# A change to a kernel

A Trainium2 kernel in Tile for eight cores. Each change is traced through the code before it is run; then its result is given, and at the end why.

## The inputs

From the reference program:

~~~python
kernel_name = 'mk_decoder_preln_d1_seqx_r8_2ffd64'
~~~

The reference program's inputs, by name, type and shape, before any split over the cores:

~~~text
x: bfloat16 [8, 256, 128]
ctx_1024: bfloat16 [8, 512, 128]
L0_attn_Wq: bfloat16 [128, 128]
L0_attn_Wk: bfloat16 [128, 128]
L0_attn_Wv: bfloat16 [128, 128]
L0_attn_bias_table: bfloat16 [255, 16]
L0_attn_ln_gamma: bfloat16 [128]
L0_attn_ln_beta: bfloat16 [128]
L0_xattn_ln_m_g: bfloat16 [128]
L0_xattn_ln_m_b: bfloat16 [128]
L0_xattn_ln_l_g: bfloat16 [128]
L0_xattn_ln_l_b: bfloat16 [128]
L0_xattn_Wq: bfloat16 [128, 1024]
L0_xattn_Wkv: bfloat16 [128, 2048]
L0_xattn_Wout: bfloat16 [1024, 128]
L0_ffn_Wg: bfloat16 [8, 128]
L0_ffn_W1: bfloat16 [8, 128, 512]
L0_ffn_W2: bfloat16 [8, 256, 128]
~~~

## The kernel

This version passes the check below.

~~~python
import concourse.bass as bass
from concourse import mybir
F32 = mybir.dt.float32
F16 = mybir.dt.float16
BF16 = mybir.dt.bfloat16
U32 = mybir.dt.uint32
ALU = mybir.AluOpType
ACT = mybir.ActivationFunctionType
AX = mybir.AxisListType
EPS = 1e-5
CAP = 640
QS = 0.125 ** 0.5
def input_shard_spec():
    return {
        "x": (("core_a", "core_b", "hbm"), None, None),
        "ctx_1024": (("core_a", "core_b", "hbm"), None, None),
    }
def kernel(tc, ins, outs):
    nc = tc.nc
    x_d, c_d, out = ins["x"], ins["ctx_1024"], outs[0]
    from contextlib import ExitStack
    with ExitStack() as es:
        sb = es.enter_context(tc.sbuf_pool(name="sb", bufs=1))
        wk = es.enter_context(tc.sbuf_pool(name="wk", bufs=2))
        hp = es.enter_context(tc.sbuf_pool(name="hp", bufs=8))
        dr = es.enter_context(tc.tile_pool(name="dr", bufs=1, space=bass.MemoryType.DRAM))
        pss = es.enter_context(tc.psum_pool(name="pss", bufs=2))
        psv = es.enter_context(tc.psum_pool(name="psv", bufs=3))
        psa = es.enter_context(tc.psum_pool(name="psa", bufs=1))
        def sc_tile():
            return pss.tile([128, 1024], F32, name="sc")
        def ms_tile(shape, dt=F32):
            return psv.tile(shape, dt, name="pv")
        def pv_tile(shape, dt=F32):
            return psv.tile(shape, dt, name="pv")
        order = es.enter_context(ExitStack())
        order.enter_context(tc.manual_schedule())
        bt = ins["L0_attn_bias_table"]
        ext = dr.tile([255, 16], BF16, name="ext")
        nc.scalar.dma_start(out=ext[0:127, :], in_=bt[128:255, :])
        nc.scalar.dma_start(out=ext[127:255, :], in_=bt[254:255, :].to_broadcast([128, 16]))
        nc.scalar.preload_act_table_set("natural_log_exp_and_others")
        pid = nc.vector.partition_id()
        warm = sb.tile([128, 256], BF16, name="warm")
        idf = sb.tile([128, 128], F32, name="idf")
        hm = sb.tile([128, 16], F32, name="hm")
        ones_b = sb.tile([128, 128], BF16, name="ones_b")
        tri = sb.tile([128, 128], BF16, name="tri")
        ramp = sb.tile([128, 16], F32, name="ramp")
        iot = sb.tile([128, 8], F32, name="iot")
        idh = sb.tile([128, 128], F16, name="idh")
        idb = sb.tile([128, 128], BF16, name="idb")
        mhalf = sb.tile([128, 1], F32, name="mhalf")
        va = sb.tile([128, 2, 16, 9], F16, name="va")
        v2 = sb.tile([128, 6, 16, 65], F16, name="v2")
        q2 = sb.tile([128, 2, 8, 128], F16, name="q2")
        epst = sb.tile([128, 2], F32, name="epst")
        rows = {}
        nc.vector.memset(warm[:], 0.0)
        nc.gpsimd.memset(hm[:], 1.0)
        nc.gpsimd.affine_select(out=hm[:], in_=hm[:], compare_op=ALU.is_ge, fill=0.0, base=0,
                                pattern=[[-8, 16]], channel_multiplier=1)
        nc.gpsimd.affine_select(out=hm[:], in_=hm[:], compare_op=ALU.is_ge, fill=0.0, base=7,
                                pattern=[[8, 16]], channel_multiplier=-1)
        nc.gpsimd.memset(idf[:], 1.0)
        nc.gpsimd.affine_select(out=idf[:], in_=idf[:], compare_op=ALU.is_equal, fill=0.0, base=0,
                                pattern=[[-1, 128]], channel_multiplier=1)
        nc.gpsimd.memset(va[:, :, :, 8:9], 1.0)
        nc.gpsimd.memset(v2[:, :, :, 64:65], 1.0)
        nc.gpsimd.memset(mhalf[:], -0.5)
        nc.gpsimd.memset(ones_b[:], 1.0)
        nc.vector.memset(epst[:, 0:1], EPS)
        x = sb.tile([128, 2, 128], BF16, name="x")
        nc.sync.dma_start(out=x[:], in_=x_d.rearrange("o (n p) d -> p (o n) d", p=128))
        w1 = sb.tile([128, 3, 128], BF16, name="w1")
        for k, nm in enumerate(("Wq", "Wk", "Wv")):
            nc.sync.dma_start(out=w1[:, k, :], in_=ins["L0_attn_" + nm][:, :])
        c = sb.tile([128, 4, 128], BF16, name="c")
        nc.sync.dma_start(out=c[:], in_=c_d.rearrange("o (p n) d -> p (o n) d", p=128))
        tb1 = sb.tile([128, 128, 16], BF16, name="tb1")
        tb0 = sb.tile([128, 128, 16], BF16, name="tb0")
        a1 = bt[:, :]
        nc.sync.dma_start(out=tb1[:], in_=bass.AP(a1.tensor, a1.offset, [[16, 128], [16, 128], [1, 16]]))
        aff = sb.tile([4, 128], BF16, name="aff")
        for k, nm in enumerate(("m_g", "m_b", "l_g", "l_b")):
            nc.sync.dma_start(out=aff[k:k + 1, :], in_=ins["L0_xattn_ln_" + nm].rearrange("(o d) -> o d", o=1))
        a0 = ext[:, :]
        nc.sync.dma_start(out=tb0[:], in_=bass.AP(a0.tensor, a0.offset, [[16, 128], [16, 128], [1, 16]]))
        cbc = sb.tile([128, 16], BF16, name="cbc")
        nc.sync.dma_start(out=cbc[:], in_=bt[254:255, :].to_broadcast([128, 16]))
        for nm in ("L0_attn_ln_gamma", "L0_attn_ln_beta"):
            rows[nm] = sb.tile([128, 128], BF16, name="bc" + nm)
            nc.sync.dma_start(out=rows[nm][:],
                              in_=ins[nm].rearrange("(o d) -> o d", o=1).to_broadcast([128, 128]))
        wkv = sb.tile([128, 2048], BF16, name="wkv")
        nc.sync.dma_start(out=wkv[:], in_=ins["L0_xattn_Wkv"][:, :])
        wq2 = sb.tile([128, 1024], BF16, name="wq2")
        nc.sync.dma_start(out=wq2[:], in_=ins["L0_xattn_Wq"][:, :])
        wg = sb.tile([8, 128], BF16, name="wg")
        nc.sync.dma_start(out=wg[:], in_=ins["L0_ffn_Wg"][:, :])
        wout = sb.tile([128, 8, 128], BF16, name="wout")
        nc.sync.dma_start(out=wout[:], in_=ins["L0_xattn_Wout"].rearrange("(c p) d -> p c d", p=128))
        fw1 = sb.tile([128, 8, 512], BF16, name="fw1")
        nc.sync.dma_start(out=fw1[:], in_=ins["L0_ffn_W1"].rearrange("e d f -> d e f"))
        fw2 = sb.tile([128, 8, 2, 128], BF16, name="fw2")
        nc.sync.dma_start(out=fw2[:], in_=ins["L0_ffn_W2"].rearrange("e (c p) d -> p e c d", p=128))
        gam, bet = rows["L0_attn_ln_gamma"], rows["L0_attn_ln_beta"]
        def ln_stats(srcs, tag):
            n = len(srcs)
            st = wk.tile([128, n, 6], F32, name="st" + tag)
            mv = wk.tile([128, n, 2], F32, name="mv" + tag)
            for t in range(n):
                nc.vector.bn_stats(st[:, t, :], srcs[t])
            for t in range(n):
                nc.vector.bn_aggr(mv[:, t, :], st[:, t, :])
            lv = wk.tile([128, n], F32, name="lv" + tag)
            rs = wk.tile([128, n], F32, name="rs" + tag)
            nc.scalar.activation(lv[:], mv[:, :, 1], ACT.Ln, bias=epst[:, 0:1])
            nc.scalar.activation(rs[:], lv[:], ACT.Exp, scale=-0.5)
            return mv, rs
        def ln_stats_pow(src, tag, second=False):
            st = wk.tile([128, 6], F32, name="st" + tag)
            mv = wk.tile([128, 1, 2], F32, name="mv" + tag)
            nc.vector.bn_stats(st[:], src)
            nc.vector.bn_aggr(mv[:, 0, :], st[:])
            ve = wk.tile([128, 1], F32, name="ve" + tag)
            if second:
                nc.vector.tensor_scalar(ve[:], mv[:, 0, 1:2], 1.0 + EPS, EPS * EPS, ALU.mult, ALU.add)
            else:
                nc.vector.tensor_scalar(ve[:], mv[:, 0, 1:2], EPS, None, ALU.add)
            rs = wk.tile([128, 1], F32, name="rs" + tag)
            nc.gpsimd.tensor_tensor(rs[:], ve[:], mhalf[:], op=ALU.pow)
            return mv, rs
        def ln_apply(eng, dst, src, mv, rs, t):
            eng.tensor_scalar(dst, src, mv[:, t, 0:1], rs[:, t:t + 1], ALU.subtract, ALU.mult)
        wp = pv_tile([128, 256])
        def warm_into(p, n):
            for _ in range(n):
                nc.tensor.matmul(p[:, 0:256], warm[:, 0:128], warm[:], start=True, stop=True)
        def warm_ms(n):
            warm_into(ms_tile([128, 256]), n)
        def warm_up(n):
            for _ in range(n):
                nc.tensor.matmul(wp[:], warm[:, 0:128], warm[:], start=True, stop=True)
        warm_up(13)
        m4 = sb.tile([128, 4], F32, name="m4")
        mask = sb.tile([128, 4, 128], F16, name="mask")
        nc.vector.tensor_reduce(m4[:], hm[:].rearrange("p (g j) -> p j g", j=4), axis=AX.X, op=ALU.add)
        nc.vector.tensor_copy(mask[:], m4[:].unsqueeze(2).to_broadcast([128, 4, 128]))
        idb_p = ms_tile([128, 3, 128], BF16)
        mv, rs = ln_stats([x[:, 0, :], x[:, 1, :]], "x")
        nc.vector.tensor_copy(idb[:], idf[:])
        h = sb.tile([128, 2, 128], F32, name="h")
        for t in range(2):
            ln_apply(nc.vector, h[:, t, :], x[:, t, :], mv, rs, t)
        for k in range(3):
            nc.tensor.transpose(idb_p[:, k, :], w1[:, k, :], idb[:])
        wT = sb.tile([128, 3, 128], BF16, name="wT")
        nc.scalar.copy(wT[:], idb_p[:])
        hT_p = pv_tile([128, 2, 128])
        for t in range(2):
            nc.tensor.transpose(hT_p[:, t, :], h[:, t, :], idf[:])
        warm_up(2)
        stc = sb.tile([128, 4, 6], F32, name="stc")
        mvc = sb.tile([128, 4, 2], F32, name="mvc")
        lvc = sb.tile([128, 4], F32, name="lvc")
        rsc = sb.tile([128, 4], F32, name="rsc")
        nc.vector.bn_stats(stc[:, 0, :], c[:, 0, :])
        hTh = sb.tile([128, 256], F16, name="hTh")
        hTr = sb.tile([128, 2, 128], F16, name="hTr")
        hTl = sb.tile([128, 2, 128], F16, name="hTl")
        nc.vector.tensor_copy(hTh[:], hT_p[:].rearrange("p a b -> p (a b)"))
        qk_p = ms_tile([128, 2, 256])
        for k in range(2):
            nc.tensor.matmul(qk_p[:, k, :], wT[:, k, :], hTh[:], start=True, stop=True)
        warm_up(4)
        nc.vector.bn_stats(stc[:, 1, :], c[:, 1, :])
        q1 = sb.tile([128, 2, 128], F16, name="q1")
        k1 = sb.tile([128, 256], F16, name="k1")
        nc.vector.tensor_copy(q1[:].rearrange("p a b -> p (a b)"), qk_p[:, 0, :])
        nc.scalar.copy(k1[:], qk_p[:, 1, :])
        nc.scalar.copy(hTr[:], hT_p[:, :, ::-1])
        qbd = sb.tile([128, 2, 4, 128], F16, name="qbd")
        pt1 = {}
        def s1_mask(it):
            nc.vector.tensor_tensor(qbd[:, it], q1[:, it, :].unsqueeze(1).to_broadcast([128, 4, 128]), mask[:], op=ALU.mult)
        def s1_scores(it, gp, jt):
            s = sc_tile()
            for k in range(2):
                rows_ = slice(64 * gp + 32 * k, 64 * gp + 32 * k + 32)
                nc.tensor.matmul(s[:, k * 512:(k + 1) * 512], k1[rows_, jt * 128:(jt + 1) * 128],
                                 qbd[rows_, it].rearrange("p a b -> p (a b)"), start=True, stop=True)
            pt = sb.tile([128, 8, 128], F16, name="pt1_%d%d%d" % (it, gp, jt))
            nc.scalar.activation(pt[:].rearrange("p a c -> p (a c)"), s[:], ACT.Exp, scale=128 ** -0.5)
            pt1[it, gp, jt] = pt
        vr = sb.tile([128, 2, 2, 16, 8], F16, name="vr")
        def values():
            p = ms_tile([128, 2, 128])
            for t in range(2):
                nc.tensor.matmul(p[:, t, :], hTh[:, t * 128:(t + 1) * 128], wT[:, 2, :], start=True, stop=True)
            p2_ = pv_tile([128, 2, 128])
            for t in range(2):
                nc.tensor.matmul(p2_[:, t, :], hTr[:, t, :], wT[:, 2, :], start=True, stop=False)
                nc.tensor.matmul(p2_[:, t, :], hTl[:, t, :], wT[:, 2, :], start=False, stop=True)
            vp = p2_[:].rearrange("p t (h c) -> p t h c", c=8)
            nc.vector.tensor_copy(vr[:, :, 0], vp)
            for t in range(2):
                nc.vector.bn_aggr(mvc[:, t, :], stc[:, t, :])
            nc.vector.tensor_tensor(vr[:, :, 1], vp, vr[:, :, 0], op=ALU.subtract)
            for t in range(2, 4):
                nc.vector.bn_aggr(mvc[:, t, :], stc[:, t, :])
            nc.vector.tensor_copy(va[:, :, :, 0:8], p[:].rearrange("p t (h c) -> p t h c", c=8))
        cz = sb.tile([128, 4, 128], F32, name="cz")
        kvT = sb.tile([128, 768], F16, name="kvT")
        affT = sb.tile([128, 4], F32, name="affT")
        mg, mb, lg, lb = [affT[:, k:k + 1] for k in range(4)]
        def ctx_norm():
            nc.scalar.activation(lvc[:], mvc[:, :, 1], ACT.Ln, bias=epst[:, 0:1])
            nc.scalar.activation(rsc[:], lvc[:], ACT.Exp, scale=-0.5)
            for t in range(4):
                ln_apply(nc.gpsimd if t == 3 else nc.vector, cz[:, t, :], c[:, t, :], mvc, rsc, t)
        def ctx_transpose():
            af_p = pv_tile([128, 4], BF16)
            nc.tensor.transpose(af_p[:], aff[:], idb[0:4, 0:4])
            nc.vector.tensor_copy(affT[:], af_p[:])
        def ctx_transpose_b():
            cT_p = ms_tile([128, 4, 128])
            for t in range(4):
                nc.tensor.transpose(cT_p[:, t, :], cz[:, t, :], idf[:])
            nc.scalar.activation(kvT[:, 0:512], cT_p[:].rearrange("p a b -> p (a b)"), ACT.Identity, bias=mb, scale=mg)
        xb = sb.tile([128, 2, 128], F32, name="xb")
        accb = {}
        def warm_acc(n):
            if not accb:
                accb[0] = psa.tile([128, 2, 2, 16, 8], F32, name="acc")
            for _ in range(n):
                nc.tensor.matmul(accb[0][:, 0].rearrange("p a b c -> p (a b c)"), warm[:, 0:128], warm[:],
                                 start=True, stop=True, skip_group_check=True)
        def bias_head(hd):
            b_p = accb[0]
            nc.tensor.matmul(b_p[:, :, :, hd, :], tb0[:, :, hd], vr[:, :, :, hd, :],
                             start=(hd == 0), stop=False, skip_group_check=True)
            nc.tensor.matmul(b_p[:, 0, :, hd, :], tb1[:, :, hd], vr[:, 1, :, hd, :],
                             start=False, stop=(hd == 15), skip_group_check=True)
        bias = sb.tile([128, 2, 16, 8], F32, name="bias")
        far = sb.tile([128, 16, 8], F32, name="far")
        def bias_far():
            p = pv_tile([128, 16, 8])
            for hl in range(2):
                nc.tensor.matmul(p[:], ones_b[:], vr[:, 0, hl], start=(hl == 0), stop=(hl == 1))
            nc.vector.tensor_tensor(far[:], p[:], cbc[:].unsqueeze(2).to_broadcast([128, 16, 8]), op=ALU.mult)
        def bias_far_add():
            nc.vector.tensor_tensor(bias[:, 1], bias[:, 1], far[:], op=ALU.add)
        def bias_evac():
            b_p = accb[0]
            nc.vector.tensor_copy(bias[:], b_p[:, :, 0])
            nc.vector.tensor_tensor(bias[:], bias[:], b_p[:, :, 1], op=ALU.add)
        rec = sb.tile([128, 2, 2, 16], F32, name="rec")
        x1 = sb.tile([128, 2, 128], F32, name="x1")
        latl = sb.tile([128, 256], F16, name="latl")
        kT = sb.tile([128, 8, 768], F16, name="kT")
        st8 = {}
        def s1_pv(it):
            op = st8["op", it] = pv_tile([128, 16, 9])
            for hd in range(16):
                for jt in range(2):
                    nc.tensor.matmul(op[:, hd, :], pt1[it, hd // 8, jt][:, hd % 8, :], va[:, jt, hd, :],
                                     start=(jt == 0), stop=(jt == 1))
        def s1_norm_a(it):
            op = st8["op", it]
            nc.vector.reciprocal(rec[:, 0, it, :], op[:, :, 8])
            o1 = st8["o1", it] = wk.tile([128, 128], F32, name="o1")
            o1v = o1[:].rearrange("p (h c) -> p h c", c=8)
            nc.vector.tensor_tensor(o1v, op[:, :, 0:8], rec[:, 0, it, :].unsqueeze(2).to_broadcast([128, 16, 8]),
                                    op=ALU.mult)
            nc.vector.tensor_tensor(o1v, o1v, bias[:, it], op=ALU.add)
            mv, rs = st8["mv", it] = ln_stats_pow(o1[:], "o")
            nc.vector.scalar_tensor_tensor(o1[:], o1[:], mv[:, 0, 0:1], gam[:], ALU.subtract, ALU.mult)
        def s1_norm_b(it):
            mv, rs = st8["mv", it]
            nc.vector.scalar_tensor_tensor(x1[:, it, :], st8["o1", it][:], rs[:, 0:1], xb[:, it, :], ALU.mult, ALU.add)
            st8["ml", it] = ln_stats_pow(x1[:, it, :], "l", second=True)
        def latent_z(it):
            mv, rs = st8["ml", it]
            z = st8["z", it] = wk.tile([128, 128], F32, name="z")
            ln_apply(nc.vector, z[:], x1[:, it, :], mv, rs, 0)
        def latent_a(it):
            z = st8["z", it]
            zT_p = ms_tile([128, 128])
            nc.tensor.transpose(zT_p[:], z[:], idf[:])
            cols = slice(it * 128, (it + 1) * 128)
            hi = kvT[:, 512 + it * 128:512 + (it + 1) * 128]
            latf = wk.tile([128, 128], F32, name="latf")
            nc.vector.tensor_scalar(latf[:], zT_p[:], lg, lb, ALU.mult, ALU.add)
            nc.vector.tensor_copy(hi, latf[:])
            nc.vector.tensor_tensor(latl[:, cols], latf[:], hi, op=ALU.subtract)
        def q2_mm(it, half):
            cols = slice(it * 128, (it + 1) * 128)
            hi = kvT[:, 512 + it * 128:512 + (it + 1) * 128]
            p = st8["q", it, half] = pv_tile([128, 4, 128])
            for k in range(4):
                pr = half * 4 + k
                nc.tensor.matmul(p[:, k, :], wq2[:, pr * 128:(pr + 1) * 128], hi, start=(k == 0), stop=False,
                                 skip_group_check=True)
            for k in range(4):
                pr = half * 4 + k
                nc.tensor.matmul(p[:, k, :], wq2[:, pr * 128:(pr + 1) * 128], latl[:, cols], start=False, stop=(k == 3),
                                 skip_group_check=True)
        def q2_ev(it, half, eng=0):
            p = st8["q", it, half]
            dst = q2[:, it, half * 4:half * 4 + 4, :]
            if eng:
                nc.scalar.activation(dst, p[:], ACT.Copy, scale=QS)
            else:
                nc.vector.tensor_scalar(dst, p[:], QS, None, ALU.mult)
        def s1_finish(it):
            s1_pv(it)
            s1_norm_a(it)
            s1_norm_b(it)
        def latent(it):
            latent_z(it)
            latent_a(it)
            for half in range(2):
                q2_mm(it, half)
                q2_ev(it, half)
        def k_ctx(pr, eng):
            p = pv_tile([128, 512])
            nc.tensor.matmul(p[:], wkv[:, pr * 128:(pr + 1) * 128], kvT[:, 0:512], start=True, stop=True)
            (nc.scalar.copy if eng else nc.vector.tensor_copy)(kT[:, pr, 0:512], p[:])
        def kc_unit(j, dummies=0):
            p = sc_tile()
            warm_into(p, dummies)
            for k in range(2):
                pr = 2 * j + k
                nc.tensor.matmul(p[:, k * 512:(k + 1) * 512], wkv[:, pr * 128:(pr + 1) * 128], kvT[:, 0:512],
                                 start=True, stop=True)
            nc.scalar.copy(kT[:, 2 * j:2 * j + 2, 0:512], p[:].rearrange("p (a b) -> p a b", a=2))
        def v_unit(jt):
            p = sc_tile()
            for hf in range(2):
                nc.tensor.matmul(p[:, hf * 512:(hf + 1) * 512], kvT[:, jt * 128:(jt + 1) * 128],
                                 wkv[:, 1024 + hf * 512:1024 + (hf + 1) * 512], start=True, stop=True)
            nc.scalar.copy(v2[:, jt, :, 0:64], p[:].rearrange("p (h c) -> p h c", c=64))
        def k_lat_half(it, half, eng=0):
            lo = 512 + it * 128
            p = pv_tile([128, 4, 128])
            for k in range(4):
                pr = half * 4 + k
                nc.tensor.matmul(p[:, k, :], wkv[:, pr * 128:(pr + 1) * 128], kvT[:, lo:lo + 128],
                                 start=True, stop=True)
            (nc.scalar.copy if eng else nc.vector.tensor_copy)(kT[:, half * 4:half * 4 + 4, lo:lo + 128], p[:])
        def k_lat(it):
            for half in range(2):
                k_lat_half(it, half)
        def v_proj(jt, hf, eng=0):
            p = pv_tile([128, 512])
            nc.tensor.matmul(p[:], kvT[:, jt * 128:(jt + 1) * 128],
                             wkv[:, 1024 + hf * 512:1024 + (hf + 1) * 512], start=True, stop=True)
            (nc.scalar.copy if eng else nc.vector.tensor_copy)(v2[:, jt, hf * 8:(hf + 1) * 8, 0:64],
                                                               p[:].rearrange("p (h c) -> p h c", c=64))
        ptA, ptB = {}, {}
        def s2_ctx(it, pr):
            s = sc_tile()
            for jt in range(4):
                for r in range(2):
                    rows_ = slice(64 * r, 64 * r + 64)
                    nc.tensor.matmul(s[:, r * 512 + jt * 128:r * 512 + (jt + 1) * 128],
                                     kT[rows_, pr, jt * 128:(jt + 1) * 128], q2[rows_, it, pr, :], start=True, stop=True)
            pt = sb.tile([128, 2, 4, 128], F16, name="ptA%d_%d" % (it, pr))
            nc.scalar.activation(pt[:].rearrange("p a b c -> p (a b c)"), s[:], ACT.Exp, scale=0.125 / QS)
            ptA[it, pr] = pt
        def s2_lat(it, pp):
            s = sc_tile()
            for k in range(2):
                pr = pp * 2 + k
                for j2 in range(2):
                    for r in range(2):
                        rows_ = slice(64 * r, 64 * r + 64)
                        o = r * 512 + k * 256 + j2 * 128
                        nc.tensor.matmul(s[:, o:o + 128], kT[rows_, pr, 512 + j2 * 128:512 + (j2 + 1) * 128],
                                         q2[rows_, it, pr, :], start=True, stop=True)
            pt = sb.tile([128, 2, 2, 2, 128], F16, name="ptB%d_%d" % (it, pp))
            nc.scalar.activation(pt[:].rearrange("p a b c d -> p (a b c d)"), s[:], ACT.Exp, scale=0.125 / QS)
            ptB[it, pp] = pt
        def p2(it, pr, r, jt):
            return ptA[it, pr][:, r, jt, :] if jt < 4 else ptB[it, pr // 2][:, r, pr % 2, jt - 4, :]
        x2 = sb.tile([128, 2, 128], F32, name="x2")
        accs = {}
        pooled = set()
        def pv_part(it, pp, ks, tag=""):
            n = len(ks)
            op = pv_tile([128, 2 * n, 65])
            for i, k in enumerate(ks):
                pr = 2 * pp + k
                for r in range(2):
                    for jt in range(6):
                        nc.tensor.matmul(op[:, 2 * i + r, :], p2(it, pr, r, jt), v2[:, jt, 2 * pr + r, :],
                                         start=(jt == 0), stop=(jt == 5))
            lo = 4 * pp + 2 * ks[0]
            rc = rec[:, 1, it, lo:lo + 2 * n]
            nc.vector.reciprocal(rc, op[:, :, 64])
            o = wk.tile([128, 2 * n, 64], F32, name="o2" + tag)
            nc.vector.tensor_tensor(o[:], op[:, :, 0:64], rc.unsqueeze(2).to_broadcast([128, 2 * n, 64]), op=ALU.mult)
            st8["o", it, pp, ks[0]] = o
        def ms_warm(n):
            p = ms_tile([128, 512])
            warm_into(p, n)
            return p
        def tr_part(it, pp, ks, tag="", dummies=0):
            n = len(ks)
            o = st8["o", it, pp, ks[0]]
            oT_p = ms_warm(dummies)[:, 0:n * 128].rearrange("p (a b) -> p a b", b=128)
            for i in range(n):
                nc.tensor.transpose(oT_p[:, i, :], o[:, 2 * i:2 * i + 2, :].rearrange("p r c -> p (r c)"), idf[:])
            oT = wk.tile([128, 2, n, 128], F16, name="oT" + tag)
            nc.vector.tensor_copy(oT[:, 0], oT_p)
            nc.vector.tensor_tensor(oT[:, 1], oT_p, oT[:, 0], op=ALU.subtract)
            for i, k in enumerate(ks):
                st8["oT", it, pp, k] = oT, i
        def out_pv(it, pp, pool=True):
            pv_part(it, pp, [0, 1])
            if not pool:
                return
            ov = st8["o", it, pp, 0][:].rearrange("p (k r) c -> p k (r c)", r=2)
            pooled.add((it, pp))
            oh = st8["oh", it, pp] = wk.tile([128, 2, 2, 128], F16, name="o2h")
            nc.gpsimd.tensor_copy(oh[:, 0], ov)
            nc.gpsimd.tensor_tensor(oh[:, 1], ov, oh[:, 0], op=ALU.subtract)
        def out_tr(it, pp, dummies=0):
            if (it, pp) not in pooled:
                return tr_part(it, pp, [0, 1], "", dummies)
            oh = st8["oh", it, pp]
            oT_p = ms_tile([128, 2, 2, 128], F16)
            for hl in range(2):
                for k in range(2):
                    nc.tensor.transpose(oT_p[:, hl, k, :], oh[:, hl, k, :], idh[:])
            oT = wk.tile([128, 2, 2, 128], F16, name="oT")
            nc.vector.tensor_copy(oT[:], oT_p[:])
            for k in range(2):
                st8["oT", it, pp, k] = oT, k
        def out_w(it, pp, ks=(0, 1)):
            first = not accs
            if first:
                accs[0] = psa.tile([128, 2, 128], F32, name="acc")
            for k in ks:
                oT, i = st8["oT", it, pp, k]
                for hl in range(2):
                    nc.tensor.matmul(accs[0][:, it, :], oT[:, hl, i, :], wout[:, 2 * pp + k, :],
                                     start=(first and k == 0 and hl == 0), stop=(pp == 3 and k == 1 and hl == 1),
                                     skip_group_check=True)
            if pp == 3 and ks[-1] == 1:
                nc.vector.tensor_tensor(x2[:, it, :], accs[0][:, it, :], x1[:, it, :], op=ALU.add)
                if it == 1:
                    accs.clear()
        def s2_out(it, pp):
            out_pv(it, pp)
            out_tr(it, pp)
            out_w(it, pp)
        wgT = sb.tile([128, 8], F32, name="wgT")
        tTh = sb.tile([128, 256], F16, name="tTh")
        mx = sb.tile([128, 2, 8], F32, name="mx")
        oh = sb.tile([128, 2, 2, 8], BF16, name="oh")
        gw = sb.tile([128, 2, 2, 8], F32, name="gw")
        w = sb.tile([128, 2, 8], F32, name="w")
        df = sb.tile([128, 2, 1], F32, name="df")
        def router(it, dummies=0):
            xT_p = ms_warm(dummies)[:, 0:128]
            nc.tensor.transpose(xT_p, x2[:, it, :], idf[:])
            st = wk.tile([128, 6], F32, name="stt")
            nc.vector.bn_stats(st[:], x2[:, it, :])
            xTf = wk.tile([128, 128], F32, name="xTf")
            nc.vector.tensor_copy(xTf[:], xT_p)
            st8["xT", it] = xTf, st
        def router_s(it):
            xTf, st = st8["xT", it]
            mv = wk.tile([128, 1, 2], F32, name="mvt")
            nc.vector.bn_aggr(mv[:, 0, :], st[:])
            ve = wk.tile([128, 1], F32, name="vet")
            nc.vector.tensor_scalar(ve[:], mv[:, 0, 1:2], EPS, None, ALU.add)
            rs = wk.tile([128, 1], F32, name="rst")
            nc.gpsimd.tensor_tensor(rs[:], ve[:], mhalf[:], op=ALU.pow)
            st8["rt", it] = mv, rs
        def router_2(it, dummies=0):
            xTf, st = st8["xT", it]
            lg_p = ms_warm(dummies)[:, 0:8]
            nc.tensor.matmul(lg_p, xTf[:], wgT[:], start=True, stop=True)
            ix = wk.tile([128, 8], U32, name="ix")
            nc.vector.max_with_indices(mx[:, it, :], ix[:], lg_p)
            nc.vector.tensor_tensor(oh[:, it], iot[:].unsqueeze(1).to_broadcast([128, 2, 8]),
                                    ix[:, 0:2].unsqueeze(2).to_broadcast([128, 2, 8]), op=ALU.is_equal)
        def router_z(it):
            mv, rs = st8["rt", it]
            tz = st8["tz"] = wk.tile([128, 128], F32, name="tz")
            ln_apply(nc.vector, tz[:], x2[:, it, :], mv, rs, 0)
        def router_t(it, dummies=0):
            p = pv_tile([128, 512])
            warm_into(p, dummies)
            nc.tensor.transpose(p[:, 0:128], st8["tz"][:], idf[:])
            nc.vector.tensor_copy(tTh[:, it * 128:(it + 1) * 128], p[:, 0:128])
        def router_b(it):
            router_z(it)
            router_t(it)
        def gates_a(it):
            nc.vector.tensor_scalar(df[:, it], mx[:, it, 0:1], mx[:, it, 1:2], 0.5, ALU.subtract, ALU.mult)
        def gates_b(it):
            mv, rs = st8["rt", it]
            th = wk.tile([128, 1], F32, name="th")
            nc.scalar.activation(th[:], df[:, it], ACT.Tanh, scale=rs[:, 0:1])
            gt = wk.tile([128, 2, 1], F32, name="gt")
            nc.gpsimd.tensor_scalar(gt[:, 0], th[:], 0.5, 0.5, ALU.mult, ALU.add)
            nc.gpsimd.tensor_scalar(gt[:, 1], th[:], -0.5, 0.5, ALU.mult, ALU.add)
            nc.gpsimd.tensor_tensor(gw[:, it], oh[:, it], gt[:].to_broadcast([128, 2, 8]), op=ALU.mult)
            nc.gpsimd.tensor_tensor(w[:, it], gw[:, it, 0], gw[:, it, 1], op=ALU.add)
        def gates(it):
            gates_a(it)
            gates_b(it)
        wm = sb.tile([128, 2, 8], F32, name="wm")
        rmask = sb.tile([128, 8], F32, name="rmask")
        good = sb.tile([128, 64], F32, name="good")
        gmin = sb.tile([128, 1], BF16, name="gmin")
        def flags():
            rv = rec[:].rearrange("p a b c -> p (a b c)")
            lo_ok = wk.tile([128, 64], F32, name="lo_ok")
            nc.vector.tensor_scalar(lo_ok[:], rv, 1.0 / 6e4, None, ALU.is_ge)
            nc.vector.scalar_tensor_tensor(good[:], rv, 1.0, lo_ok[:], ALU.is_le, ALU.mult)
        def flags_b():
            nc.vector.tensor_reduce(gmin[:], good[:], axis=AX.X, op=ALU.min)
        cnts = [sb.tile([128, 10], F32, name="cnt%d" % k) for k in range(2)]
        calls = [sb.tile([128, 8, 10], F32, name="call%d" % k) for k in range(2)]
        yb = sb.tile([128, 2, 128], BF16, name="yb")
        every = [sb.tile([128, 8, 128], BF16, name="every%d" % t) for t in range(2)]
        group = [list(range(8))]
        block, free = ExitStack(), []
        def send(cc, sem, dst, src):
            cc.remote_dma_broadcast_einops(dst[:], src, remote_sem=sem, repeat="R p f -> S p R f")
        def open_block():
            cc = block.enter_context(tc.collective(replica_groups=group, sems=3,
                                                   shared_outs=[calls[0][:], every[0][:], every[1][:]]))
            free.extend([cc, list(cc.sems)])
        def exchange(dst, src):
            if free:
                cc, sems = free
                sem = sems.pop(0)
                send(cc, sem, dst, src[:])
                cc.wait_inc(sem, 16, acquire=[dst[:]])
            else:
                with tc.collective(replica_groups=group, shared_outs=[dst[:]], sems=1) as cc:
                    send(cc, cc.sems[0], dst, src[:])
                    cc.wait_inc(cc.sems[0], 16, acquire=[dst[:]])
            return dst
        def outputs():
            if not free:
                open_block()
                free[1].pop(0)
            cc, sems = free
            for t in range(2):
                combine(t)
                send(cc, sems[t], every[t], yb[:, t, :])
            for t in range(2):
                cc.wait_inc(sems[t], 16, acquire=[every[t][:]])
                for half in range(2):
                    (nc.scalar if half and t else nc.sync).dma_start(
                        out=out[half * 4:half * 4 + 4, t * 128:(t + 1) * 128, :].rearrange("r p d -> p r d"),
                        in_=every[t][:, half * 4:half * 4 + 4, :])
            block.close()
            free.clear()
        def counts(flagged, dummies=0):
            cnt_p = ms_warm(dummies)
            for t in range(2):
                for k in range(2):
                    nc.tensor.matmul(cnt_p[:, 0:8], ones_b[:], oh[:, t, k, :], start=(t == 0 and k == 0),
                                     stop=(t == 1 and k == 1))
            nc.tensor.matmul(cnt_p[:, 8:9], ones_b[:], gmin[:], start=True, stop=True)
            cnt = cnts[flagged]
            nc.vector.tensor_copy(cnt[:, 0:9], cnt_p[:, 0:9])
            return exchange(calls[flagged], cnt)
        def positions():
            pos_p = ms_tile([128, 2, 8])
            for k in range(2):
                nc.tensor.matmul(pos_p[:, 0, :], tri[:], oh[:, 0, k, :], start=(k == 0), stop=(k == 1))
            for k in range(2):
                nc.tensor.matmul(pos_p[:, 1, :], tri[:], oh[:, 1, k, :], start=(k == 0), stop=False)
                nc.tensor.matmul(pos_p[:, 1, :], ones_b[:], oh[:, 0, k, :], start=False, stop=(k == 1))
            pos = sb.tile([128, 2, 8], F32, name="pos")
            nc.vector.tensor_copy(pos[:], pos_p[:])
            return pos
        def weights(call, pos):
            ctmp = sb.tile([128, 8, 8], F32, name="ctmp")
            nc.vector.tensor_tensor(ctmp[:], call[:, :, 0:8].rearrange("p r e -> p e r"),
                                    rmask[:].unsqueeze(1).to_broadcast([128, 8, 8]), op=ALU.mult)
            base = sb.tile([128, 8], F32, name="base")
            nc.vector.tensor_reduce(base[:], ctmp[:], axis=AX.X, op=ALU.add)
            nc.vector.tensor_tensor(pos[:], pos[:], base[:].unsqueeze(1).to_broadcast([128, 2, 8]), op=ALU.add)
            nc.vector.scalar_tensor_tensor(wm[:], pos[:], float(CAP) - 0.5, w[:], ALU.is_lt, ALU.mult)
        ye = sb.tile([128, 2, 8, 128], F16, name="ye")
        yr = sb.tile([128, 8, 128], F16, name="yr")
        def up(t, e2):
            h_p = sc_tile()
            for k in range(2):
                for f in range(4):
                    o = (f // 2) * 512 + k * 256 + (f % 2) * 128
                    nc.tensor.matmul(h_p[:, o:o + 128], fw1[:, 2 * e2 + k, f * 128:(f + 1) * 128],
                                     tTh[:, t * 128:(t + 1) * 128], start=True, stop=True)
            ge = wk.tile([128, 512], F16, name="ge")
            nc.scalar.activation(ge[:], h_p[:, 0:512], ACT.Gelu)
            st8["h", t, e2] = h_p, ge
        def gate(t, e2):
            h_p, ge = st8["h", t, e2]
            he = st8["he", t, e2] = hp.tile([128, 4, 128], F16, name="he")
            nc.vector.tensor_tensor(he[:].rearrange("p a b -> p (a b)"), h_p[:, 512:1024], ge[:], op=ALU.mult)
        def gate_sb(t, e2, eng):
            h_p, ge = st8["h", t, e2]
            gg = wk.tile([128, 512], F16, name="gg")
            nc.scalar.copy(gg[:], h_p[:, 512:1024])
            he = st8["he", t, e2] = hp.tile([128, 4, 128], F16, name="he")
            st8["gg"] = lambda: eng.tensor_tensor(he[:].rearrange("p a b -> p (a b)"), gg[:], ge[:], op=ALU.mult)
        def gate_mul():
            st8.pop("gg")()
        def down(t, e4):
            y_p = pv_tile([128, 4, 128])
            for k in range(4):
                for f in range(2):
                    nc.tensor.matmul(y_p[:, k, :], st8["he", t, 2 * e4 + k // 2][:, 2 * (k % 2) + f, :],
                                     fw2[:, 4 * e4 + k, f, :], start=(f == 0), stop=(f == 1))
            st8["y", t, e4] = y_p
        def down_ev(t, e4):
            nc.scalar.copy(yr[:, 4 * e4:4 * e4 + 4, :], st8["y", t, e4][:])
        def scale_ps(t, e4):
            es_ = slice(4 * e4, 4 * e4 + 4)
            nc.vector.tensor_tensor(ye[:, t, es_, :], st8["y", t, e4][:],
                                    wm[:, t, es_].unsqueeze(2).to_broadcast([128, 4, 128]), op=ALU.mult)
        def scale_sb(t):
            nc.gpsimd.tensor_tensor(ye[:, t, 0:4, :], yr[:, 0:4, :],
                                    wm[:, t, 0:4].unsqueeze(2).to_broadcast([128, 4, 128]), op=ALU.mult)
            for e in range(4, 8):
                nc.scalar.activation(ye[:, t, e, :], yr[:, e, :], ACT.Copy, scale=wm[:, t, e:e + 1])
        def experts(t):
            for e4 in range(2):
                for e2 in (2 * e4, 2 * e4 + 1):
                    up(t, e2)
                    gate(t, e2)
                down(t, e4)
                scale_ps(t, e4)
        def combine(t):
            f_p = psa.tile([128, 128], F32, name="acc")
            for e in range(8):
                nc.tensor.matmul(f_p[:], idh[:], ye[:, t, e, :], start=(e == 0), stop=(e == 7))
            nc.vector.tensor_tensor(yb[:, t, :], f_p[:], x2[:, t, :], op=ALU.add)
        def safe_exp(dst, scores, n, scale):
            m = wk.tile([128, 1], F32, name="m")
            nc.vector.tensor_reduce(m[:], scores, axis=AX.X, op=ALU.max)
            nm = wk.tile([128, 1], F32, name="nm")
            nc.vector.tensor_scalar(nm[:], m[:], -scale, None, ALU.mult)
            pe = wk.tile([128, 6, 128], F16, name="pe")
            nc.scalar.activation(pe[:, 0:n].rearrange("p a b -> p (a b)"), scores, ACT.Exp, bias=nm[:, 0:1],
                                 scale=scale)
            tp = ms_tile([128, 6, 128], F16)
            for j in range(n):
                nc.tensor.transpose(tp[:, j, :], pe[:, j, :], idh[:])
            for j in range(n):
                nc.vector.tensor_copy(dst[j], tp[:, j, :])
        def safe_attention():
            for it in range(2):
                for hd in range(16):
                    s = sc_tile()
                    rows_ = slice(hd // 4 * 32, hd // 4 * 32 + 32)
                    nc.tensor.matmul(s[:, 0:256], qbd[rows_, it, hd % 4, :], k1[rows_, :], start=True, stop=True)
                    safe_exp([pt1[it, hd // 8, jt][:, hd % 8, :] for jt in range(2)], s[:, 0:256], 2, 128 ** -0.5)
                s1_finish(it)
                latent(it)
            for it in range(2):
                k_lat(it)
                for hf in range(2):
                    v_proj(4 + it, hf)
            for it in range(2):
                for hd in range(16):
                    pr, r = hd // 2, hd % 2
                    s = sc_tile()
                    for a, b in ((0, 512), (512, 768)):
                        nc.tensor.matmul(s[:, a:b], q2[64 * r:64 * r + 64, it, pr, :], kT[64 * r:64 * r + 64, pr, a:b],
                                         start=True, stop=True)
                    safe_exp([p2(it, pr, r, jt) for jt in range(6)], s[:, 0:768], 6, 0.125 / QS)
                for pp in range(4):
                    s2_out(it, pp)
        s1_mask(0)
        s1_scores(0, 0, 0)
        nc.vector.tensor_tensor(hTl[:], hT_p[:, :, ::-1], hTr[:], op=ALU.subtract)
        s1_scores(0, 0, 1)
        for t in range(2, 4):
            nc.vector.bn_stats(stc[:, t, :], c[:, t, :])
        values()
        warm_acc(4)
        s1_mask(1)
        s1_scores(0, 1, 0)
        warm_acc(2)
        for hd in range(4):
            bias_head(hd)
        ctx_norm()
        s1_scores(0, 1, 1)
        for hd in range(4, 12):
            bias_head(hd)
        nc.gpsimd.tensor_tensor(xb[:], x[:], bet[:].unsqueeze(1).to_broadcast([128, 2, 128]), op=ALU.add)
        s1_scores(1, 0, 0)
        for hd in range(12, 16):
            bias_head(hd)
        s1_scores(1, 0, 1)
        ctx_transpose()
        bias_evac()
        s1_pv(0)
        s1_norm_a(0)
        s1_scores(1, 1, 0)
        ctx_transpose_b()
        s1_scores(1, 1, 1)
        nc.gpsimd.tensor_copy(idh[:], idf[:])
        s1_norm_b(0)
        warm_acc(1)
        kc_unit(0)
        latent_z(0)
        bias_far()
        kc_unit(1)
        bias_far_add()
        latent_a(0)
        kc_unit(2)
        v_proj(0, 0)
        q2_mm(0, 0)
        q2_ev(0, 0, 1)
        s1_pv(1)
        s2_ctx(0, 0)
        s1_norm_a(1)
        s2_ctx(0, 1)
        q2_mm(0, 1)
        q2_ev(0, 1)
        s1_norm_b(1)
        v_proj(1, 0)
        warm_acc(2)
        s2_ctx(0, 2)
        latent_z(1)
        warm_acc(2)
        s2_ctx(0, 3)
        v_proj(2, 0)
        s2_ctx(0, 4)
        kc_unit(3)
        latent_a(1)
        s2_ctx(0, 5)
        k_lat_half(0, 0)
        k_lat_half(1, 0)
        s2_ctx(0, 6)
        v_proj(3, 0)
        s2_ctx(0, 7)
        v_proj(4, 0)
        v_proj(5, 0)
        s2_lat(0, 0)
        k_lat_half(0, 1)
        s2_lat(0, 1)
        k_lat_half(1, 1)
        out_pv(0, 0)
        q2_mm(1, 0)
        q2_ev(1, 0)
        s2_lat(0, 2)
        v_proj(0, 1)
        nc.gpsimd.affine_select(out=tri[:], in_=ones_b[:], compare_op=ALU.is_gt, fill=0.0, base=0,
                                pattern=[[1, 128]], channel_multiplier=-1)
        nc.gpsimd.memset(ramp[:, 0:8], 1.0)
        nc.gpsimd.memset(ramp[:, 8:16], 0.0)
        nc.gpsimd.iota(iot[:], pattern=[[1, 8]], base=0, channel_multiplier=0, allow_small_or_imprecise_dtypes=True)
        for k in range(2):
            nc.gpsimd.memset(cnts[k][:, 9:10], 0.0)
        open_block()
        q2_mm(1, 1)
        q2_ev(1, 1)
        v_proj(1, 1, 1)
        s2_lat(0, 3)
        out_pv(0, 1)
        v_proj(2, 1)
        wgs = sb.tile([8, 1], F32, name="wgs")
        wgc = sb.tile([8, 128], F32, name="wgc")
        nc.vector.tensor_reduce(wgs[:], wg[:], axis=AX.X, op=ALU.add)
        nc.vector.tensor_scalar(wgs[:], wgs[:], 1.0 / 128, None, ALU.mult)
        nc.vector.tensor_scalar(wgc[:], wg[:], wgs[:, 0:1], None, ALU.subtract)
        v_proj(3, 1, 1)
        out_tr(0, 0)
        s2_lat(1, 0)
        s2_ctx(1, 0)
        v_proj(4, 1)
        v_proj(5, 1)
        out_pv(0, 2)
        out_w(0, 0)
        p = ms_tile([128, 8])
        nc.tensor.transpose(p[:], wgc[:], idf[0:8, 0:8])
        nc.vector.tensor_copy(wgT[:], p[:])
        out_tr(0, 1)
        s2_ctx(1, 1)
        s2_lat(1, 1)
        out_pv(0, 3)
        nc.vector.tensor_copy(rmask[:], ramp[:, bass.ds(8 - pid, 8)])
        out_w(0, 1)
        out_tr(0, 2)
        s2_ctx(1, 2)
        s2_ctx(1, 3)
        out_pv(1, 0, False)
        out_w(0, 2)
        out_tr(0, 3)
        s2_lat(1, 2)
        s2_ctx(1, 4)
        out_pv(1, 1, False)
        out_w(0, 3)
        out_tr(1, 0)
        s2_ctx(1, 5)
        out_tr(1, 1)
        s2_lat(1, 3)
        out_w(1, 0)
        router(0)
        router_s(0)
        out_w(1, 1)
        router_2(0)
        gates_a(0)
        router_z(0)
        out_pv(1, 2, False)
        s2_ctx(1, 6)
        s2_ctx(1, 7)
        router_t(0)
        pv_part(1, 3, [0], "a")
        out_tr(1, 2)
        pv_part(1, 3, [1], "b")
        tr_part(1, 3, [0], "a")
        up(0, 0)
        gate_sb(0, 0, nc.gpsimd)
        gate_mul()
        tr_part(1, 3, [1], "b")
        out_w(1, 2)
        out_w(1, 3, [0])
        out_w(1, 3, [1])
        router(1)
        up(0, 1)
        gate_sb(0, 1, nc.vector)
        flags()
        flags_b()
        up(0, 2)
        router_s(1)
        router_2(1)
        gate_mul()
        gate_sb(0, 2, nc.vector)
        call = counts(0)
        router_z(1)
        gate_mul()
        up(0, 3)
        router_t(1, 1)
        gate_sb(0, 3, nc.vector)
        up(1, 0)
        gates_a(1)
        gates_b(0)
        gates_b(1)
        up(1, 1)
        gate_mul()
        gate(1, 0)
        down(0, 0)
        gate(1, 1)
        up(1, 2)
        down_ev(0, 0)
        up(1, 3)
        gate(1, 2)
        pos = positions()
        down(0, 1)
        down_ev(0, 1)
        gate(1, 3)
        down(1, 0)
        weights(call, pos)
        scale_sb(0)
        scale_ps(1, 0)
        down(1, 1)
        scale_ps(1, 1)
        gsum = sb.tile([128, 1], F32, name="gsum")
        gint = sb.tile([128, 1], mybir.dt.int32, name="gint")
        outputs()
        nc.vector.tensor_reduce(gsum[:], call[:, :, 8], axis=AX.X, op=ALU.add)
        nc.vector.tensor_copy(gint[:], gsum[:])
~~~

## The check

Each version is built for the chip and then run in the instruction-level simulator with its race detector on. The run must end, and the outputs must be finite and agree with the reference within bounds. A version can fail by a data race, a semaphore race, a deadlock, NaN or inf, wrong values, a read of memory that it has not written, or a refusal by the build. The simulator fills memory that was never written with NaN and refuses most reads of bytes that still belong to an earlier tile. Tile gives a tile its slot at its first write; tiles of one tag take their slots in the order in which the code first writes them, while other ready work may be reordered; a deadlock over slots is found when the kernel is built.

## Change 1, to the kernel above

~~~diff
--- before.py
+++ after.py
@@ -548,14 +548,20 @@
                     send(cc, cc.sems[0], dst, src[:])
                     cc.wait_inc(cc.sems[0], 16, acquire=[dst[:]])
             return dst
+        sent = set()
+        def output(t):
+            combine(t)
+            send(free[0], free[1][t], every[t], yb[:, t, :])
+            sent.add(t)
         def outputs():
             if not free:
                 open_block()
                 free[1].pop(0)
             cc, sems = free
             for t in range(2):
-                combine(t)
-                send(cc, sems[t], every[t], yb[:, t, :])
+                if t not in sent:
+                    combine(t)
+                    send(cc, sems[t], every[t], yb[:, t, :])
             for t in range(2):
                 cc.wait_inc(sems[t], 16, acquire=[every[t][:]])
                 for half in range(2):
@@ -564,6 +570,7 @@
                         in_=every[t][:, half * 4:half * 4 + 4, :])
             block.close()
             free.clear()
+            sent.clear()
         def counts(flagged, dummies=0):
             cnt_p = ms_warm(dummies)
             for t in range(2):
@@ -594,24 +601,28 @@
             nc.vector.scalar_tensor_tensor(wm[:], pos[:], float(CAP) - 0.5, w[:], ALU.is_lt, ALU.mult)
         ye = sb.tile([128, 2, 8, 128], F16, name="ye")
         yr = sb.tile([128, 8, 128], F16, name="yr")
-        def up(t, e2):
-            h_p = sc_tile()
+        def up(t, e2, apart=False):
+            if apart:
+                halves = [ms_tile([128, 512]) for _ in range(2)]
+            else:
+                h_p = sc_tile()
+                halves = [h_p[:, 0:512], h_p[:, 512:1024]]
             for k in range(2):
                 for f in range(4):
-                    o = (f // 2) * 512 + k * 256 + (f % 2) * 128
-                    nc.tensor.matmul(h_p[:, o:o + 128], fw1[:, 2 * e2 + k, f * 128:(f + 1) * 128],
+                    o = k * 256 + (f % 2) * 128
+                    nc.tensor.matmul(halves[f // 2][:, o:o + 128], fw1[:, 2 * e2 + k, f * 128:(f + 1) * 128],
                                      tTh[:, t * 128:(t + 1) * 128], start=True, stop=True)
             ge = wk.tile([128, 512], F16, name="ge")
-            nc.scalar.activation(ge[:], h_p[:, 0:512], ACT.Gelu)
-            st8["h", t, e2] = h_p, ge
+            nc.scalar.activation(ge[:], halves[0][:, 0:512], ACT.Gelu)
+            st8["h", t, e2] = halves[1], ge
         def gate(t, e2):
             h_p, ge = st8["h", t, e2]
             he = st8["he", t, e2] = hp.tile([128, 4, 128], F16, name="he")
-            nc.vector.tensor_tensor(he[:].rearrange("p a b -> p (a b)"), h_p[:, 512:1024], ge[:], op=ALU.mult)
+            nc.vector.tensor_tensor(he[:].rearrange("p a b -> p (a b)"), h_p[:, 0:512], ge[:], op=ALU.mult)
         def gate_sb(t, e2, eng):
             h_p, ge = st8["h", t, e2]
             gg = wk.tile([128, 512], F16, name="gg")
-            nc.scalar.copy(gg[:], h_p[:, 512:1024])
+            nc.scalar.copy(gg[:], h_p[:, 0:512])
             he = st8["he", t, e2] = hp.tile([128, 4, 128], F16, name="he")
             st8["gg"] = lambda: eng.tensor_tensor(he[:].rearrange("p a b -> p (a b)"), gg[:], ge[:], op=ALU.mult)
         def gate_mul():
@@ -630,10 +641,14 @@
             nc.vector.tensor_tensor(ye[:, t, es_, :], st8["y", t, e4][:],
                                     wm[:, t, es_].unsqueeze(2).to_broadcast([128, 4, 128]), op=ALU.mult)
         def scale_sb(t):
-            nc.gpsimd.tensor_tensor(ye[:, t, 0:4, :], yr[:, 0:4, :],
-                                    wm[:, t, 0:4].unsqueeze(2).to_broadcast([128, 4, 128]), op=ALU.mult)
-            for e in range(4, 8):
-                nc.scalar.activation(ye[:, t, e, :], yr[:, e, :], ACT.Copy, scale=wm[:, t, e:e + 1])
+            for e4 in range(2):
+                es_ = slice(4 * e4, 4 * e4 + 4)
+                nc.gpsimd.tensor_tensor(ye[:, t, es_, :], yr[:, es_, :],
+                                        wm[:, t, es_].unsqueeze(2).to_broadcast([128, 4, 128]), op=ALU.mult)
+        def scale_act(t, e4):
+            for k in range(4):
+                e = 4 * e4 + k
+                nc.scalar.activation(ye[:, t, e, :], st8["y", t, e4][:, k, :], ACT.Copy, scale=wm[:, t, e:e + 1])
         def experts(t):
             for e4 in range(2):
                 for e2 in (2 * e4, 2 * e4 + 1):
@@ -642,7 +657,7 @@
                 down(t, e4)
                 scale_ps(t, e4)
         def combine(t):
-            f_p = psa.tile([128, 128], F32, name="acc")
+            f_p = ms_tile([128, 128])
             for e in range(8):
                 nc.tensor.matmul(f_p[:], idh[:], ye[:, t, e, :], start=(e == 0), stop=(e == 7))
             nc.vector.tensor_tensor(yb[:, t, :], f_p[:], x2[:, t, :], op=ALU.add)
@@ -772,18 +787,18 @@
         s2_lat(0, 3)
         out_pv(0, 1)
         v_proj(2, 1)
+        v_proj(3, 1, 1)
+        v_proj(4, 1)
+        v_proj(5, 1, 1)
+        s2_lat(1, 0)
+        out_tr(0, 0)
+        out_pv(0, 2)
+        s2_ctx(1, 0)
         wgs = sb.tile([8, 1], F32, name="wgs")
         wgc = sb.tile([8, 128], F32, name="wgc")
         nc.vector.tensor_reduce(wgs[:], wg[:], axis=AX.X, op=ALU.add)
         nc.vector.tensor_scalar(wgs[:], wgs[:], 1.0 / 128, None, ALU.mult)
         nc.vector.tensor_scalar(wgc[:], wg[:], wgs[:, 0:1], None, ALU.subtract)
-        v_proj(3, 1, 1)
-        out_tr(0, 0)
-        s2_lat(1, 0)
-        s2_ctx(1, 0)
-        v_proj(4, 1)
-        v_proj(5, 1)
-        out_pv(0, 2)
         out_w(0, 0)
         p = ms_tile([128, 8])
         nc.tensor.transpose(p[:], wgc[:], idf[0:8, 0:8])
@@ -811,13 +826,13 @@
         out_w(1, 0)
         router(0)
         router_s(0)
+        out_pv(1, 2, False)
+        s2_ctx(1, 6)
         out_w(1, 1)
+        s2_ctx(1, 7)
         router_2(0)
         gates_a(0)
         router_z(0)
-        out_pv(1, 2, False)
-        s2_ctx(1, 6)
-        s2_ctx(1, 7)
         router_t(0)
         pv_part(1, 3, [0], "a")
         out_tr(1, 2)
@@ -827,46 +842,47 @@
         gate_sb(0, 0, nc.gpsimd)
         gate_mul()
         tr_part(1, 3, [1], "b")
+        gates_b(0)
+        up(0, 1)
+        gate_sb(0, 1, nc.gpsimd)
+        gate_mul()
         out_w(1, 2)
         out_w(1, 3, [0])
         out_w(1, 3, [1])
+        up(0, 2)
+        gate_sb(0, 2, nc.vector)
         router(1)
-        up(0, 1)
-        gate_sb(0, 1, nc.vector)
+        router_s(1)
+        up(0, 3)
+        router_2(1)
+        gates_a(1)
+        gates_b(1)
         flags()
         flags_b()
-        up(0, 2)
-        router_s(1)
-        router_2(1)
-        gate_mul()
-        gate_sb(0, 2, nc.vector)
         call = counts(0)
         router_z(1)
         gate_mul()
-        up(0, 3)
-        router_t(1, 1)
         gate_sb(0, 3, nc.vector)
+        router_t(1)
+        gate_mul()
+        down(0, 0)
+        down_ev(0, 0)
+        pos = positions()
         up(1, 0)
-        gates_a(1)
-        gates_b(0)
-        gates_b(1)
+        weights(call, pos)
         up(1, 1)
-        gate_mul()
         gate(1, 0)
-        down(0, 0)
-        gate(1, 1)
-        up(1, 2)
-        down_ev(0, 0)
-        up(1, 3)
-        gate(1, 2)
-        pos = positions()
         down(0, 1)
         down_ev(0, 1)
+        scale_sb(0)
+        gate(1, 1)
+        up(1, 2, True)
+        down(1, 0)
+        gate(1, 2)
+        up(1, 3)
+        scale_act(1, 0)
         gate(1, 3)
-        down(1, 0)
-        weights(call, pos)
-        scale_sb(0)
-        scale_ps(1, 0)
+        output(0)
         down(1, 1)
         scale_ps(1, 1)
         gsum = sb.tile([128, 1], F32, name="gsum")
~~~

### Trace

1. The diff, hunk by hunk.
- `output(t)` and the set `sent`: `combine(t)` plus a send on `free[1][t]`. `outputs()` skips tiles already in `sent`, then clears the set.
- `up(..., apart)`: the two 512-column halves are either slices of one `sc` tile or two `pv` tiles. `gate` and `gate_sb` now index `0:512`.
- `scale_sb`: both expert halves go to GpSimd. New `scale_act` reads the `y` PSUM tile on ScalarE.
- `combine`: `f_p` moves from tag `acc` (bufs 1) to tag `pv` (bufs 3).
- Second attention stage: `v_proj(3..5,1)`, `s2_lat(1,0)`, `out_tr(0,0)`, `out_pv(0,2)`, `s2_ctx(1,0)` reordered around the `wgs/wgc` work.
- `out_pv(1,2,False)`, `s2_ctx(1,6)` and `s2_ctx(1,7)` move before `router_2(0)`.
- Tail: gates, router, counts, expert matmuls and weights reordered; `output(0)` is called before `down(1,1)`.

2. Semaphores of the block. `open_block` stores `free = [cc, [s0, s1, s2]]`. `counts(0)` calls `exchange`, which runs `sems.pop(0)`, sends on s0 and waits 16 on it. The list becomes `[s1, s2]`. Does `output(0)` come after that pop? Yes: it stands far below `call = counts(0)`, so `free[1][0]` is s1. In `outputs()`, `free` is non-empty, so no second pop occurs. t=0 is in `sent` and skipped; t=1 sends on `sems[1]`, which is s2. The waits use `sems[0]`=s1 and `sems[1]`=s2, 16 each. One send and one wait per semaphore.

3. Could the earlier send race with anything on the receiving side? `every[0]` is in the `shared_outs` of `open_block`, and no printed line before the wait touches it. The source `yb[:, 0, :]` is written once, by `combine(0)`; `combine(1)` writes `yb[:, 1, :]`, a disjoint 128-column slice. Nothing overwrites the source while the send is in flight.

4. Layout of `up`. Formerly `o = (f//2)*512 + k*256 + (f%2)*128`; now the half is selected by `f//2` and `o = k*256 + (f%2)*128`. For k=1, f=3: formerly 896, now 384 in half 1, the same element. `he` block index is `2k + f%2`, which `down` reads as `2*(k%2)+f`. With `apart`, the tiles are [128,512] fp32, 2048 bytes, exactly one bank each. Each matmul is its own start/stop group, and the Trainium skill's PSUM page states that `first_mm` clears bits, not data, so earlier columns in the bank keep their values. `gate` takes one PSUM input and one SBUF input, the permitted single PSUM tensor for VectorE.

5. Tiles of `pv` at the tail, in the order of their first writes from `counts`: cnt, router_t(1), y(0,0), pos, y(0,1), half0, half1, y(1,0), f(0), y(1,1), f(1). Does any new tile need a release that is written later than itself?
- half0 needs the release of y(0,0) or of pos: `down_ev(0,0)` is earlier.
- half1 needs the other of these two: pos's copy is inside `positions()`.
- y(1,0) needs y(0,1): `down_ev(0,1)` is earlier.
- f(0) needs half0: its Gelu is inside `up(1,2,True)`.
- y(1,1) needs half1: `gate(1,2)` is earlier.
- f(1) needs y(1,0): `scale_act(1,0)` is earlier.
Every release precedes its claimant in the written order, so in-order queues can always advance along that order.

6. Slots of `sc` (2): up(0,2)=a, up(0,3)=b, up(1,0)=a, up(1,1)=b, up(1,3)=a. The claim of up(1,0) needs `gate_sb(0,2)`; up(1,1) needs `gate_sb(0,3)`; up(1,3) needs `gate(1,0)`. All three stand earlier.

7. Slots of `ge` (2), which live until the multiply. up(0,2) needs the (0,0) multiply and up(0,3) the (0,1) multiply; both `gate_mul()` calls precede. up(1,0) needs (0,2), multiplied after `router_z(1)`; up(1,1) needs (0,3), multiplied after `router_t(1)`. up(1,2) needs `gate(1,0)`, up(1,3) needs `gate(1,1)`. Is the single key `st8["gg"]` ever overwritten unpopped? The calls alternate set, pop four times: (0,0), (0,1), (0,2), (0,3). `he` has 8 buffers for 8 tiles.

8. Reads moved ahead of writers? `gates_b(0)` needs `st8["rt",0]` from `router_s(0)`, `df[:,0]` from `gates_a(0)` and `oh[:,0]` from `router_2(0)`; all are above. `gates_b(1)` follows `router_s(1)`, `router_2(1)`, `gates_a(1)`. `router(1)` follows `out_w(1,3,[1])`, which writes `x2[:,1]`. `counts(0)` follows both `router_2` calls and `flags_b`; `flags` reads all of `rec`, whose last part comes from `pv_part(1,3,[1])`, earlier. `weights` multiplies by both halves of `w`, already written.

9. Expert chain. `down(0,0)` wants `he` of (0,0),(0,1); `down(0,1)` wants (0,2),(0,3); all multiplied. `down(1,0)` follows `gate(1,0)` and `gate(1,1)`; `down(1,1)` follows `gate(1,2)` and `gate(1,3)`. `ye[:,0]` is filled for e=0..7 by the loop in `scale_sb(0)` after both `down_ev` calls. `ye[:,1,0:4]` comes from `scale_act(1,0)`, `ye[:,1,4:8]` from `scale_ps(1,1)`. GpSimd sees only SBUF (`yr`, `wm`, `ye`, and `gg`, `ge`, `he` in the (0,0) and (0,1) products). ScalarE may read PSUM, and its output is SBUF fp16.

10. Attention moves. `out_pv(0,2)` needs v2 heads 8..11 for jt 0..5: `v_proj(0..5,1)` all precede it. The pooled `o2h` tag has 2 slots, so the third tile needs `out_tr(0,0)`, which stands just before it. `out_pv(1,2,False)` reads ptA(1,4), ptA(1,5) and ptB(1,2), all earlier. Its `o2` slot was that of `out_pv(1,0)`, already transposed by `out_tr(1,0)`. `oT` for `out_tr(1,2)` needs the one consumed by `out_w(1,0)`, earlier. `router_t(0)` reads `st8["tz"]` before `router_z(1)` replaces it.

11. Could the moved GpSimd work wait on a peer circularly? Each core sends its counts with no dependence on incoming data, and only `weights` onward reads `call`. `output(0)` needs `call`, whose sends on every core precede it. The engine carrying `wait_inc` is not printed; with either choice the written order stays executable.

12. Forecast: no fault emerged. The riskiest new access is the pair of `pv` tiles in `up(1,2,True)`, the second of them held across `down(1,0)` with three slots; `gate(1,2)` standing before `output(0)` and `down(1,1)` closes it. The early send on `free[1][0]` is second, closed by `sems.pop(0)` and `if t not in sent`. The version is expected to pass.

Verdict before the run: it passes the check (chance of passing: 88 in 100).

### Result

The version passed the check.

## Why change 1 passed

A near version read memory that it had not written, or went out of bounds:

~~~text
concourse.bass_interp.WorkerFailure: Worker process crashed during simulation: 1 (exit code 1), 2 (exit code 1), 3 (exit code 1), 4 (exit code 1), 5 (exit code 1), 6 (exit code 1), 7 (exit code 1), 8 (exit code 1)
Worker 1 raised RuntimeError: Attempt to read data for sbuf tensor yr_279 (id: 83) accessed memory that's uninitialized
(The other workers' errors are in this exception's `raised`, and on stderr.)
~~~

From that version to this one:

~~~diff
--- before.py
+++ after.py
@@ -871,9 +871,9 @@
         up(1, 0)
         weights(call, pos)
-        scale_sb(0)
         up(1, 1)
         gate(1, 0)
         down(0, 1)
         down_ev(0, 1)
+        scale_sb(0)
         gate(1, 1)
         up(1, 2, True)
~~~

The place that the near version broke is the order of `scale_sb(0)` against the second evacuation. In the new `scale_sb` the loop `for e4 in range(2)` makes GpSimd read all of `yr`: columns 0:4 come from `down_ev(0, 0)`, columns 4:8 from `down_ev(0, 1)`, which runs `nc.scalar.copy(yr[:, 4 * e4:4 * e4 + 4, :], ...)`. Here `scale_sb(0)` stands after `down_ev(0, 1)`, so both halves have a writer earlier in the code, and Tile orders the GpSimd reads behind those ScalarE copies.

The near version differs only in where that call stands. It called `scale_sb(0)` straight after `weights(call, pos)`, before `down(0, 1)` and `down_ev(0, 1)`. No write to `yr[:, 4:8]` existed yet for the read to depend on, and its run stopped with "sbuf tensor yr_279 (id: 83) accessed memory that's uninitialized". The message names the tensor, not the slice; the trip `e4 = 1` is the reader, since only `scale_sb` reads `yr` and `down_ev(0, 0)`, earlier in the code, had already filled the other half.

The rule comes from the code and the message: a dependency binds a read to writes that come earlier in the code, and a GpSimd `tensor_tensor` read of bytes never written, such as this one, is refused. In the kernel before the change, both `down_ev` calls also preceded `scale_sb(0)`.

On a chip. No chip run of this version is shown, and a pass in the simulator leaves that open.

The trace in hindsight. The forecast was right. Step 9 decided it: `ye[:,0]` is filled "after both `down_ev` calls", which is exactly the order that the near version lacked. Step 12 ranked the two `pv` tiles of `up(1,2,True)` and the early send as riskiest and did not name `yr`. The order of the `pv` tiles, the recounted `sc` and `ge` slots, offsets 896 and 384, and semaphores s0 to s2 agree with the code.



Step 11 left open which engine carries `wait_inc`: by default it executes nothing and holds no engine, and this core's later accesses to the acquired buffers wait for the count. The pass settles that the build found no deadlock over slots and, for the simulator, the early send on s1.

To carry over. When a call to a helper that reads a whole buffer is moved, and several calls fill that buffer part by part, check that it still stands after the last of those writers, not just the first.
